# A change to a kernel

A Trainium2 kernel in raw Bass. Each change is traced through the code before it is run; then its result is given, and at the end why.

## The inputs

From the reference program:

~~~python
kernel_name = 'mk_vit_tower_d1_tok_img2048_r4_af148f'
~~~

The reference program's inputs, by name, type and shape:

~~~text
x: float32 [8, 256, 64, 2]
L0_tok_log_dt: float32 [256]
L0_tok_log_w_real: float32 [256, 64]
L0_tok_w_imag: float32 [256, 64]
L0_attn_w_q: float32 [512, 2048]
L0_attn_w_k: float32 [512, 512]
L0_attn_w_v: float32 [512, 512]
L0_attn_w_o: float32 [2048, 512]
L0_ffn_select_weight: float32 [8, 512, 8]
L0_ffn_select_mean_diff: float32 [8, 512]
L0_ffn_imp_center: float32 [8]
L0_ffn_imp_slope: float32 [8]
L0_ffn_lora_update: float32 [8, 512, 8]
L0_ffn_lora_degen: float32 [8, 512, 8]
L0_ffn_bias_w: float32 [8, 512]
L0_ffn_debias_w: float32 [8, 512]
~~~

## The kernel

This version passes the check below. Parts that the changes do not touch are left out, as marked.

~~~python
from contextlib import ExitStack
import numpy as np
import concourse.bass as bass
from concourse import mybir
F32 = mybir.dt.float32
F32R = mybir.dt.float32r
I32 = mybir.dt.int32
ALU = mybir.AluOpType
ACT = mybir.ActivationFunctionType
AX = mybir.AxisListType
P = 128
NB = 8
S = 256
# ... lines 14 to 18 left out
KC = D // P
TT = S // P
WC = HD + HD + QH * HD
NE, SE, HE = 8, 8, 8
FC = NE * SE + NE + NE * HE
MC = NE * HE + NE
LE = 8
TYPES = 3
# ... lines 27 to 32 stand in the diff
ROUND = 1.5 * 2.0 ** 23
C_COS, C_SIN, C_MASK, C_ID, C_L, C_RANK, C_ONES, C_QUARTER, C_POW = 0, 256, 512, 768, 896, 920, 928, 1056, 1057
C_ALL = 1059
def constants():
    inv = (1.0 / 10000.0 ** (np.arange(0, HD, 2) / HD)).astype(np.float32)
    ang = (np.arange(S, dtype=np.float32)[None, :] * np.concatenate([inv, inv])[:, None]).astype(np.float32)
    c = np.zeros((P, C_ALL), np.float32)
    c[:, C_COS:C_COS + S] = np.cos(ang.astype(np.float64))
    sign = np.where(np.arange(HD) < HD // 2, -1.0, 1.0)[:, None]
    c[:, C_SIN:C_SIN + S] = sign * np.sin(ang.astype(np.float64))
# ... lines 43 to 45 left out
    c[:, C_L:C_L + TYPES * LE] = np.concatenate([np.arange(8), 8 * np.arange(8), 64 * np.arange(8)])[None, :]
# ... lines 47 to 54 left out
def rope_view(j):
    if j == 0:
        return (lambda t: t[:, 0, :]), (lambda c: c), (lambda t: t[:, 0, :]), (lambda t: t[:, 0:S])
    h = slice(2 * j - 1, 2 * j + 1)
    return ((lambda t: t[:, h, :]), (lambda c: c.unsqueeze(1).to_broadcast([P, 2, S])), (lambda t: t[:, h, P:S]),
# ... lines 60 to 66 left out
def steps(engine, body):
    for g in range(NG):
        for lo, hi in RUNS[g]:
            if hi - lo == 1:
                body(g, lo, lo)
            else:
                with engine.Fori(lo, hi) as b:
                    body(g, b, lo)
# ... lines 75 to 84 left out
def tower(nc, mix_c, mix_s, log_dt, log_wr, w_im, w_qkv, w_o, w_gate, w_gmul, w_upd, centers, slopes, consts, out):
    x_dram = nc.dram_tensor("mixed", [S, NB, D], F32, kind="Internal").ap()
    top = ExitStack()
    with top:
        def sem(name):
            return top.enter_context(nc.semaphore(name))
        def sb(name, shape, dt=F32, stack=top):
            return stack.enter_context(nc.sbuf_tensor(name, shape, dt))
        banks = [top.enter_context(nc.psum_tensor(f"bank{k}", [P, 512], F32)) for k in range(4)]
        pair = top.enter_context(nc.psum_tensor("bank_pair", [P, 2, 512], F32))
# ... lines 95 to 100 stand in the diff
        raw = sb("raw", [P, 2, WC])
        cst = sb("cst", [P, C_ALL])
        cosT = cst[:, C_COS:C_COS + S]
        sinT = cst[:, C_SIN:C_SIN + S]
        mask = cst[:, C_MASK:C_MASK + 2 * P]
        ident = cst[:, C_ID:C_ID + P]
        ones = cst[:, C_ONES:C_ONES + P]
# ... lines 108 to 115 left out
        vtab = sb("vtab", [P, NQ, 2, 64], F32, mixer)
        vrot = sb("vrot", [P, NQ, 2, 64], F32, mixer)
        utab = sb("utab", [P, NQ, 2, 64], F32, mixer)
        ptab = sb("ptab", [P, NQ, 2, 64], F32, mixer)
        pa = sb("pa", [P, NQ, 2, 64], F32, mixer)
        pb = sb("pb", [P, NQ, 2, 64], F32, mixer)
        cre = sb("cre", [P, NQ, 64], F32, mixer)
        cim = sb("cim", [P, NQ, 2, 64], F32, mixer)
        early = ExitStack()
        mag = sb("mag", [P, TYPES, P, LE], F32, early)
        lg = sb("lg", [P, 2, P], F32, early)
# ... lines 127 to 130 left out
        ki = sb("ki", [P, 2, P], I32, early)
        early.close()
        bt = [sb(f"bt{k}", [P, 2, QH8, 64], F32, mixer) for k in range(2)]
        g1 = [sb(f"g1{k}", [P, 2, QH8, 64], F32, mixer) for k in range(2)]
        g2 = [sb(f"g2{k}", [P, 2, QH8, 64], F32, mixer) for k in range(2)]
        st = [sb(f"st{k}", [P, 2, QH8 // 2, 64], F32, mixer) for k in range(2)]
        raw_more = sb("raw_more", [P, 2, WC], F32, mixer)
        small = ExitStack()
        ang = sb("ang", [P, TYPES, P, LE], F32, small)
# ... lines 140 to 146 stand in the diff
        wim = sb("wim", [P, P], F32, scratch)
        rho = sb("rho", [P, P], F32, scratch)
        turn = sb("turn", [P, P], F32, scratch)
        em1 = sb("em1", [P, P], F32, scratch)
        sin1 = sb("sin1", [P, P], F32, scratch)
        cos1 = sb("cos1", [P, P], F32, scratch)
        half = sb("half", [P, P], F32, scratch)
        ar = sb("ar", [P, P], F32, scratch)
        ai = sb("ai", [P, P], F32, scratch)
        dr = sb("dr", [P, P], F32, scratch)
        ndr = sb("ndr", [P, P], F32, scratch)
        ndi = sb("ndi", [P, P], F32, scratch)
        nrm = sb("nrm", [P, P], F32, scratch)
        wsq = sb("wsq", [P, P], F32, scratch)
        t0 = sb("t0", [P, P], F32, scratch)
# ... lines 162 to 169 left out
        def carve(flat):
            views, at = {}, 0
            for name, shape in sizes.items():
                n = int(np.prod(shape))
                part = flat[:, at:at + n]
# ... lines 175 to 229 left out
            engine.wait_ge(w_lo, n + 1 - by_dve)
            if by_dve:
                engine.wait_ge(w_lo_dve, by_dve)
        def raw_turn(n):
            return sum(raw_slot(m) == raw_slot(n) for m in range(n + 1))
        cst_in, par_in, mix_in, gate_in = sem("cst_in"), sem("par_in"), sem("mix_in"), sem("gate_in")
        raw_in = [sem(f"raw_in{k}") for k in range(6)]
# ... lines 237 to 245 stand in the diff
            [sem("xd_out0"), sem("xd_out1")])
        x_first, x_second, x_third, x_rest = sem("x_first"), sem("x_second"), sem("x_third"), sem("x_rest")
        pw_done, cw_mm, cw_done = sem("pw_done"), sem("cw_mm"), sem("cw_done")
        ln_st, ln_var, ln_pool, ln_rstd, xn_ready = (
            sem("ln_stats"), sem("ln_var"), sem("ln_pool"), sem("ln_rstd"), sem("xn_ready"))
        xt_ready, xt_hi, xt_lo = sem("xt_ready"), sem("xt_hi_done"), sem("xt_lo_done")
        proj, swapped, kq_cos, rot_sin, kq_rot, kq_hi, kq_lo = (
            sem("proj_ready"), sem("swapped"), sem("kq_cos"), sem("rot_sin"), sem("kq_rotated"), sem("kq_hi_done"),
            sem("kq_lo_done"))
        s_ready, s_masked, p_exp, r_ready, p_norm = (
            sem("scores_ready"), sem("scores_masked"), sem("p_exp"), sem("rinv_ready"), sem("p_norm"))
        tr_ready, pt_hi, pt_lo = sem("tr_ready"), sem("pt_hi_done"), sem("pt_lo_done")
        vt_ready, v_hi, v_lo = sem("vt_ready"), sem("v_hi_done"), sem("v_lo_done")
        pv_ready, ot_hi, ot_lo = sem("pv_ready"), sem("ot_hi_done"), sem("ot_lo_done")
        o_ready, x_added = sem("o_ready"), sem("x_added")
        f_ready, f_read, gate, e_ready, m_ready = (
            sem("f_ready"), sem("f_read"), sem("gate_chain"), sem("gate_exp"), sem("m_ready"))
        xn_scaled, xn_added, x7_added = sem("xn_scaled"), sem("xn_added"), sem("last_xn_added")
        mt_ready, mt_done, d_ready, out_ready, stored = (
            sem("mt_ready"), sem("mt_done"), sem("d_ready"), sem("out_ready"), sem("stored"))
        block = top.enter_context(nc.Block())
        def wait_apart(engine, signal, value, slot):
            engine.wait_ge(signal, value)
            if signal in (ln_var, r_ready, gate):
                nc.gpsimd.tensor_tensor(spare[:, slot:slot + 1], cst[0:1, 0:1], cst[0:1, 0:1], ALU.add)
            else:
                nc.vector.tensor_copy(spare[:, slot:slot + 1], cst[0:1, 0:1])
        @block.sync
        def _(sp):
# ... lines 275 to 282 stand in the diff
                before = [m for m in range(n) if raw_slot(m) == raw_slot(n)]
                if before:
                    wait_split(sp, before[-1])
                elif n >= NCK:
                    sp.wait_ge(xt_ready, 2 * NB)
                src = w_qkv[g, k] if k < KC else w_o[g, k - KC]
                sp.dma_start(raw_chunk(n), src).then_inc(raw_in[raw_slot(n)], 16)
            for n in range(KC):
                load_raw(n)
            for hh in range(2):
                rows, cols = slice(hh * NS, (hh + 1) * NS), slice(hh * P, (hh + 1) * P)
                sp.dma_start(cre[rows].rearrange("p q e -> p (q e)"),
                             mix_c[0:NS, cols, :].rearrange("p h c -> p (h c)")).then_inc(mix_in, 16)
                for r in range(2):
                    sp.dma_start(cim[rows, :, r, :],
                                 mix_s[0:NS, cols, :].rearrange("p (q h) c -> p q (h c)", q=NQ)).then_inc(mix_in, 16)
            sp.dma_start(fw[:], w_gate).then_inc(gate_in, 16)
            sp.dma_start(dw[:], w_upd).then_inc(gate_in, 16)
            sp.dma_start(dbs[:], w_gmul).then_inc(gate_in, 16)
            sp.dma_start(ctr[:], centers.unsqueeze(0).to_broadcast([P, NE])).then_inc(gate_in, 16)
            sp.dma_start(slp[:], slopes.unsqueeze(0).to_broadcast([P, NE])).then_inc(gate_in, 16)
            rows = x_dram.rearrange("(hh q m t) c (a j) -> q hh (t c a) m j", hh=2, q=NQ, t=2, j=64)
            with sp.Fori(0, NQ // 2) as it:
                for s in range(2):
                    sp.wait_ge(evac, it * 2 + (s + 1))
                    for hh in range(2):
                        sp.dma_start(rows[it * 2 + s, hh], st[s][:, hh, :, :]).then_inc(xd_out[s], 16)
            for s in range(2):
                sp.wait_ge(xd_out[s], 16 * 2 * (NQ // 2))
            tokens_in = x_dram.rearrange("(t p) c d -> p t c d", t=TT)
            sp.dma_start(x[:, :, 0, :], tokens_in[:, :, 0, :]).then_inc(x_first, 16)
            sp.dma_start(x[:, :, 1, :], tokens_in[:, :, 1, :]).then_inc(x_second, 16)
            sp.dma_start(x[:, :, 2, :], tokens_in[:, :, 2, :]).then_inc(x_third, 16)
            load_raw(KC)
            load_raw(KC + 1)
            for t in range(TT):
                sp.dma_start(x[:, t, 3:NB, :], tokens_in[:, t, 3:NB, :]).then_inc(x_rest, 16)
            for n in range(KC + 2, NCK * NG):
                load_raw(n)
            with sp.Fori(0, NB) as bb:
                for t in range(TT):
                    sp.wait_ge(out_ready, bb * 2 + (t + 1))
                    sp.dma_start(out[bb, t * P:(t + 1) * P, :], x[:, t, bb, :]).then_inc(stored, 16)
            sp.wait_ge(stored, 16 * NB * TT)
        @block.gpsimd
        def _(pool):
            def split_lo(n):
                k = n % NCK
                pool.wait_ge(w_hi, n + 1)
                if k < KC:
                    hi, lo = wk[:, k, :], wl[:, k, :]
# ... lines 334 to 355 stand in the diff
                    grid(g2[s][:]),
                    cim[:, q].rearrange("p r (h c) -> p (r h) c", c=NB).unsqueeze(3).to_broadcast([P, 2 * QH8, NB, LE]),
                    pb[:, q].rearrange("p r (h a) -> p (r h) a", a=LE).unsqueeze(2).to_broadcast([P, 2 * QH8, NB, LE]),
                    ALU.mult)
                nc.gpsimd.tensor_tensor(
                    grid(g1[s][:, 1:2]),
# ... lines 362 to 375 stand in the diff
                with pool.Fori(hh * NQ // 4 or 1, (hh + 1) * NQ // 4) as it:
                    for s in range(2):
                        pool.wait_ge(mixed, it * 2 + (s - 1))
                        chunk(it * 2 + s, s)
            for n in range(KC):
                split_lo(n)
            pool.wait_ge(x_first, 16)
            def norm(m):
                rstd = norm_set(m)["rstd"]
                wait_apart(pool, ln_var, m + 1, 8)
                nc.gpsimd.tensor_scalar(rstd, norm_set(m)["mv"][:, :, 1], EPS, 1.0, ALU.add, ALU.mult).then_inc(ln_pool, 1)
                pool.wait_ge(ln_pool, m + 1)
                nc.gpsimd.tensor_tensor(rstd, rstd, cst[:, C_POW:C_POW + TT], ALU.pow).then_inc(ln_rstd, 1)
            def rotate(s, rests=True):
                for j in range(3):
                    view, table, _, _ = rope_view(j)
                    pool.wait_ge(swapped, s * 3 + (j + 1))
                    nc.gpsimd.tensor_tensor(view(sw), view(sw), table(sinT), ALU.mult).then_inc(rot_sin, 1)
                for j in range(3 if rests else 0):
                    _, _, part, flat = rope_view(j)
                    pool.wait_ge(kq_hi, s * 3 + (j + 1))
                    nc.gpsimd.tensor_tensor(flat(kl), part(kq), flat(kh).bitcast(F32), ALU.subtract).then_inc(kq_lo, 1)
# ... lines 398 to 403 left out
            def add_normed(bb):
# ... lines 405 to 410 left out
                for t in range(TT):
                    pool.wait_ge(xn_scaled, bb * 2 + (t + 1))
                    nc.gpsimd.tensor_tensor(x[:, t, bb, :], x[:, t, bb, :], normed[:, t, :], ALU.add).then_inc(xn_added, 1)
# ... lines 414 to 421 left out
            def step(g, b, at):
# ... lines 423 to 438 left out
            steps(pool, step)
# ... lines 440 to 442 left out
            add_normed(NB - 3)
            add_normed(NB - 2)
        @block.scalar
        def _(act):
            def split_hi(n):
                k = n % NCK
# ... lines 449 to 455 stand in the diff
            act.wait_ge(chain, CH_RHO)
            for k in range(TYPES):
# ... lines 458 to 469 stand in the diff
            nc.scalar.activation(half[:], ang[:, 0, :, 1], ACT.Sin, scale=TWO_PI / 2)
            nc.scalar.activation(cos1[:], rnd[:, 0, :, 1], ACT.Sin, scale=-TWO_PI,
# ... lines 472 to 477 stand in the diff
            def lefts(q, s):
                nc.scalar.activation(left[s].rearrange("p (r d e) -> p r d e", r=2, d=2),
                                     utab[:, q].unsqueeze(2).to_broadcast([P, 2, 2, 64]), ACT.Copy)
                nc.scalar.activation(left_c[s], cre[:, q, :], ACT.Copy).then_inc(left_ready, 1)
            def turn_p(k):
                qs = slice(k * HALF_Q, (k + 1) * HALF_Q)
                act.wait_ge(pa_done, 2 * k + 2)
                nc.scalar.activation(pb[:, qs, 0, :], pa[:, qs, 1, :], ACT.Copy)
                nc.scalar.activation(pb[:, qs, 1, :], pa[:, qs, 0, :], ACT.Copy, scale=-1.0).then_inc(pb_done, 1)
            def edge(q, s):
                grid = bt[s][:].rearrange("p r h (i j) -> p (r h) i j", i=LE)
                nc.scalar.activation(grid[:, :, 0, :], vtab[:, q].rearrange("p r (h j) -> p (r h) j", j=LE), ACT.Copy)
                nc.scalar.activation(grid[:, :, 1:LE, 0], utab[:, q].rearrange("p r (h i) -> p (r h) i", i=LE)[:, :, 1:LE],
                                     ACT.Copy).then_inc(edges, 1)
            def evacuate(n, s):
                for hh in range(2):
                    last = nc.scalar.activation(st[s][:, hh, :, :].rearrange("p m j -> p (m j)"),
                                                banks[2 * s + hh][:, 0:4 * 64], ACT.Copy)
                last.then_inc(evac, 1)
            act.wait_ge(u_done, 1)
            for s in range(2):
                edge(s, s)
            act.wait_ge(mix_in, 16 * 6)
            for s in range(2):
                lefts(s, s)
            turn_p(0)
            for s in range(2):
# ... lines 505 to 524 stand in the diff
                evacuate(NQ - 2 + s, s)
            act.wait_ge(cw_mm, 1)
            nc.scalar.activation(cw[:], banks[7][:, 0:FC], ACT.Copy).then_inc(cw_done, 1)
            def xt1(b):
                for q in range(2):
                    act.wait_ge(xt_ready, b * 2 + (q + 1))
                    nc.scalar.activation(xt_h[:, b, 2 * q:2 * q + 2, :].rearrange("p k s -> p (k s)"),
# ... lines 532 to 537 left out
            def swap(s, parts=range(3)):
                for j in parts:
                    view, _, _, _ = rope_view(j)
# ... lines 541 to 544 left out
                    src = banks[j][:, 0:S] if j == 0 else banks[j][:].rearrange("p (h s) -> p h s", h=2)
                    nc.scalar.activation(view(sw)[0:64], src[64:128], ACT.Copy)
                    last = nc.scalar.activation(view(sw)[64:128], src[0:64], ACT.Copy)
# ... lines 548 to 550 left out
            def round_kq(s):
                for j in range(3):
                    _, _, part, flat = rope_view(j)
# ... lines 554 to 556 left out
                    nc.scalar.activation(flat(kh), part(kq), ACT.Copy).then_inc(kq_hi, 1)
# ... lines 558 to 568 left out
            def gate_exp(bb):
                act.wait_ge(gate, bb * GATE + GATE_Z)
                z = norm_set(NB + bb)["z"]
                nc.scalar.activation(z, z, ACT.Exp, scale=-1.0).then_inc(e_ready, 1)
# ... lines 573 to 592 left out
            def step(g, b, at):
# ... lines 594 to 633 left out
        def _(dve):
            links = [0]
            def link(ins):
                links[0] += 1
                ins.then_inc(chain, 1)
                dve.wait_ge(chain, links[0])
            v = nc.vector
            def expm1_parts(xin, n):
                k, r, q, p2 = (t[:].rearrange("p a b -> p (a b)")[:, 0:n] for t in (kk, rr, qq, ki))
                link(v.tensor_scalar(xin, xin, -87.0, 88.0, ALU.max, ALU.min))
                link(v.tensor_scalar(k, xin, 1.4426950408889634, ROUND, ALU.mult, ALU.add))
                link(v.tensor_scalar(k, k, ROUND, None, ALU.subtract))
                link(v.scalar_tensor_tensor(r, k, -0.693359375, xin, ALU.mult, ALU.add))
                link(v.scalar_tensor_tensor(r, k, 2.12194440e-4, r, ALU.mult, ALU.add))
                link(v.tensor_scalar(q, r, 1.0 / 5040, None, ALU.mult))
                for c in (1.0 / 720, 1.0 / 120, 1.0 / 24, 1.0 / 6, 0.5, 1.0):
                    link(v.scalar_tensor_tensor(q, q, c, r, ALU.add, ALU.mult))
                link(v.tensor_scalar(p2, k, 127.0, 8388608.0, ALU.add, ALU.mult))
                return q, p2.bitcast(F32)
            dve.wait_ge(par_in, 64)
            flat = lg[:].rearrange("p a b -> p (a b)")
            q, p2 = expm1_parts(flat, 2 * P)
            exf = ex[:].rearrange("p a b -> p (a b)")
            link(v.tensor_tensor(exf, q, p2, ALU.mult))
            link(v.tensor_tensor(exf, exf, p2, ALU.add))
            dt, mw = ex[:, 0, :], ex[:, 1, :]
            link(v.scalar_tensor_tensor(rho[:], mw, -1.0, dt, ALU.mult, ALU.mult))
# ... lines 661 to 683 stand in the diff
            link(v.reciprocal(nrm[:], nrm[:]))
            q, p2 = expm1_parts(t0[:], P)
            link(v.tensor_tensor(em1[:], q, p2, ALU.mult))
            link(v.scalar_tensor_tensor(em1[:], p2, -1.0, em1[:], ALU.add, ALU.add))
            def times_mag(tab, k):
                m = mag[:, k].rearrange("p (q h) e -> p q (h e)", q=NQ).unsqueeze(2).to_broadcast([P, NQ, 2, 64])
                return v.tensor_tensor(tab[:], tab[:], m, ALU.mult)
# ... lines 691 to 698 stand in the diff
            link(v.scalar_tensor_tensor(ar[:], t1[:], -2.0, ar[:], ALU.mult, ALU.add))
            v.tensor_tensor(dr[:], ai[:], wim[:], ALU.mult)
            v.tensor_tensor(t1[:], ar[:], mw, ALU.mult)
            v.tensor_tensor(ndi[:], ai[:], mw, ALU.mult)
# ... lines 703 to 713 stand in the diff
                return bt[s][:].rearrange("p r h (i j) -> p (r h) i j", i=LE)[:, :, 1:LE, 1:LE]
            def grid_b(s, q, n):
                def spread(col):
                    return left[s][:, col:col + 128].rearrange("p (h i) -> p h i", i=LE)[:, :, 1:LE].unsqueeze(
                        3).to_broadcast(inner)
                def row(t):
                    return t[:, q].rearrange("p r (h j) -> p (r h) j", j=LE)[:, :, 1:LE].unsqueeze(2).to_broadcast(inner)
                dve.wait_ge(left_ready, n + 1)
                v.tensor_tensor(inside(s), spread(0), row(vtab), ALU.mult)
                if not isinstance(n, int) or n:
                    dve.wait_ge(b_ready, n)
                v.tensor_tensor(tmp_grid, spread(128), row(vrot), ALU.mult).then_inc(t2_done, 1)
            def grid_g(s, q):
                shape = [P, QH8, NB, LE]
                v.tensor_tensor(g1[s][:, 0].rearrange("p h (c a) -> p h c a", c=NB),
                                left_c[s].rearrange("p (h c) -> p h c", c=NB).unsqueeze(3).to_broadcast(shape),
                                pa[:, q, 0].rearrange("p (h a) -> p h a", a=LE).unsqueeze(2).to_broadcast(shape),
                                ALU.mult).then_inc(g1_ready, 1)
            def sum_b(s, n):
                dve.wait_ge(t2_done, n + 1)
                v.tensor_tensor(inside(s), tmp_grid, inside(s), ALU.add).then_inc(b_ready, 1)
            dve.wait_ge(rot_done, 1)
            for s in range(2):
                grid_b(s, s, s)
                sum_b(s, s)
# ... lines 739 to 748 stand in the diff
                        grid_g(s, it * 2 + s)
                        sum_b(s, it * 2 + s)
            dve.wait_ge(gate_in, 80)
            for k in range(KC):
                sel = fw[:, k, 0:NE * SE].rearrange("p (n s) -> p n s", n=NE)
                mean = fw[:, k, NE * SE:NE * SE + NE]
                upd = fw[:, k, NE * SE + NE:FC].rearrange("p (n h) -> p n h", n=NE)
                row = pw[:, k, 0:FC]
                v.tensor_tensor(row[:, 0:64].rearrange("p (n s) -> p n s", n=NE), sel,
                                mean.unsqueeze(2).to_broadcast([P, NE, SE]), ALU.mult)
                v.tensor_tensor(row[:, 64:72], mean, mean, ALU.mult)
                v.tensor_tensor(row[:, 72:FC].rearrange("p (n h) -> p n h", n=NE), upd,
                                dbs[:, k, :].unsqueeze(2).to_broadcast([P, NE, HE]), ALU.mult).then_inc(pw_done, 1)
            dve.wait_ge(x_first, 16)
            def norm_stats(src, m):
                for t in range(TT):
                    v.bn_stats(stats[:, t, :], src(t)).then_inc(ln_st, 1)
# ... lines 766 to 769 left out
            def norm_apply(src, m, second=False):
# ... lines 771 to 784 left out
            def xt_rest(b):
                for q in range(2):
                    dve.wait_ge(xt_hi, b * 2 + (q + 1))
                    v.tensor_tensor(xt_l[:, b, 2 * q:2 * q + 2, :].rearrange("p k s -> p (k s)"), banks[5 + q][:],
                                    xt_h[:, b, 2 * q:2 * q + 2, :].rearrange("p k s -> p (k s)").bitcast(F32),
                                    ALU.subtract).then_inc(xt_lo, 1)
            def rope(s, j):
                view, table, _, _ = rope_view(j)
                src = banks[j][:, 0:S] if j == 0 else banks[j][:].rearrange("p (h s) -> p h s", h=2)
                dve.wait_ge(swapped, s * 3 + (j + 1))
                v.tensor_tensor(view(kq), src, table(cosT), ALU.mult).then_inc(kq_cos, 1)
            def rope_add(s, j):
                view, _, _, _ = rope_view(j)
                dve.wait_ge(rot_sin, s * 3 + (j + 1))
                dve.wait_ge(kq_cos, s * 3 + (j + 1))
                v.tensor_tensor(view(kq), view(kq), view(sw), ALU.add).then_inc(kq_rot, 1)
            def v_rest(s):
                dve.wait_ge(v_hi, s + 1)
                v.tensor_tensor(vl[:].rearrange("p t d -> p (t d)"), banks[2][:, 0:S],
                                vh[:].rearrange("p t d -> p (t d)").bitcast(F32), ALU.subtract).then_inc(v_lo, 1)
# ... lines 805 to 817 left out
            for j in range(3):
                _, _, part, flat = rope_view(j)
                dve.wait_ge(kq_hi, j + 1)
                v.tensor_tensor(flat(kl), part(kq), flat(kh).bitcast(F32), ALU.subtract).then_inc(kq_lo, 1)
            dve.wait_ge(x_third, 16)
            norm_stats(tokens(2), 2)
            def add_output(i, b, tiles=range(TT)):
                for t in tiles:
                    dve.wait_ge(o_ready, i * 2 + (t + 1))
                    v.tensor_tensor(x[:, t, b, :], banks[3 + t][:], x[:, t, b, :], ALU.add).then_inc(x_added, 1)
            def gate_read(bb, bank=0):
# ... lines 829 to 835 left out
                v.tensor_tensor(mem["gm"], f[:, :, 72:FC], cw[:, 72:FC].unsqueeze(1).to_broadcast([P, TT, 64]),
                                ALU.subtract).then_inc(f_read, 1)
            def gate_link(bb, n):
                def then(ins):
                    n[0] += 1
                    ins.then_inc(gate, 1)
# ... lines 842 to 859 left out
            def gates(bb):
# ... lines 861 to 875 left out
                v.tensor_tensor(mm[:, :, 0:64].rearrange("p t (n h) -> p t n h", n=NE),
                                mem["gm"].rearrange("p t (n h) -> p t n h", n=NE),
                                onehot.unsqueeze(3).to_broadcast([P, TT, NE, HE]), ALU.mult).then_inc(m_ready, 1)
                assert n[0] == GATE, n
            def finish(bb, first_bank=5):
# ... lines 881 to 885 left out
                for t in range(TT):
                    dve.wait_ge(d_ready, bb * 2 + (t + 1))
                    v.scalar_tensor_tensor(x[:, t, bb, :], banks[first_bank + t][:], mem["best"][:, t:t + 1],
                                           x[:, t, bb, :], ALU.mult, ALU.add).then_inc(out_ready, 1)
            def attn_rest(i, j):
                dve.wait_ge(ot_hi, i * 2 + (j + 1))
                hs = slice(2 * j, 2 * j + 2)
                v.tensor_tensor(otl[:, hs, :].rearrange("p h s -> p (h s)"), banks[j][:],
                                oth[:, hs, :].rearrange("p h s -> p (h s)").bitcast(F32),
                                ALU.subtract).then_inc(ot_lo, 1)
            def masked_scores(i, first=False):
                for j in range(QH):
                    wait_apart(dve, s_ready, i * 4 + (j + 1), j)
                    for t, cols, m in ((0, slice(0, P), mask[:, P:2 * P]), (1, slice(P, 3 * P), mask)):
                        n = 2 * j + t
                        last = v.tensor_tensor_reduce(out=sm[:, j, cols], in0=banks[3 + j][:, cols], in1=m,
                                                      scale=-SCALE, scalar=3.0e38, op0=ALU.add, op1=ALU.min,
# ... lines 903 to 912 left out
            def probs_rest(i):
                for j in range(3):
                    dve.wait_ge(pt_hi, i * 3 + (j + 1))
                    v.tensor_tensor(ptl[:, j, :], banks[5 + j][:], pth[:, j, :].bitcast(F32),
                                    ALU.subtract).then_inc(pt_lo, 1)
            def step(g, b, at):
# ... lines 919 to 947 left out
                if not (g == 0 and at == 0):
                    add_output(i - 1, (b - 1) if at else NB - 1, (0,))
                    if g < NG - 1 and at == NB - 2:
                        n = (g + 1) * NCK + KC - 1
                        dve.wait_ge(w_hi, n + 1)
                        v.tensor_tensor(wl[:, KC - 1, :], raw_chunk(n), wk[:, KC - 1, :].bitcast(F32),
                                        ALU.subtract).then_inc(w_lo_dve, 1)
# ... lines 955 to 986 left out
            for t in range(TT):
                v.scalar_tensor_tensor(x[:, t, NB - 1, :], mem["xn"][:, t, :], mem["one_minus"][:, t:t + 1],
                                       x[:, t, NB - 1, :], ALU.mult, ALU.add).then_inc(x7_added, 1)
# ... lines 990 to 993 left out
        def _(pe):
            mmul = nc.tensor.matmul
# ... lines 996 to 1002 left out
            def chunk(s):
                for m in range(QH8 // 2):
                    for k, (g, r) in enumerate(((g1, 0), (g1, 1), (g2, 0), (g2, 1))):
                        for t in range(2):
                            for hh in range(2):
                                rows = slice(hh * NS, (hh + 1) * NS)
                                last = mmul(banks[2 * s + hh][t * 64:(t + 1) * 64, m * 64:(m + 1) * 64],
                                            g[s][rows, r, 2 * m + t, :], bt[s][rows, r, 2 * m + t, :],
                                            start=m == 0 and k == 0, stop=m == QH8 // 2 - 1 and k == 3,
                                            skip_group_check=True)
                last.then_inc(mixed, 1)
            def lead(s):
                pair = lambda t: t[s][0:NS, 0, 0:2, :].rearrange("p h e -> p (h e)")
                mmul(banks[2 * s][:, 4 * P - 2:4 * P], pair(g1), pair(bt)[:, 0:2], start=True, stop=True, skip_group_check=True)
            for s in range(2):
                pe.wait_ge(b_ready, s + 1)
                pe.wait_ge(edges, s + 1)
                pe.wait_ge(g1_ready, s + 1)
                pe.wait_ge(g2_ready, s + 1)
                chunk(s)
            with pe.Fori(1, NQ // 2) as it:
                for s in range(2):
                    pe.wait_ge(b_ready, it * 2 + (s + 1))
                    pe.wait_ge(edges, it * 2 + (s + 1))
                    pe.wait_ge(g1_ready, it * 2 + (s + 1))
                    pe.wait_ge(g2_ready, it * 2 + (s + 1))
                    pe.wait_ge(evac, it * 2 + (s - 1))
                    lead(s)
                    chunk(s)
            pe.wait_ge(pw_done, KC)
# ... lines 1033 to 1038 stand in the diff
                    for k in range(2):
                        for t in range(TT):
                            col = (2 * q + k) * P
                            last = nc.tensor.transpose(banks[first_bank + q][:, k * S + t * P:k * S + (t + 1) * P],
                                                       normed[:, t, col:col + P], ident)
                    last.then_inc(xt_ready, 1)
            def project(s, b, first, after_kv, before_last):
                def parts(c):
                    cols = slice(c * HD, (c + 1) * HD)
# ... lines 1048 to 1063 left out
            def transpose_v(s):
                pe.wait_ge(swapped, s * 3 + 3)
                pe.wait_ge(kq_cos, s * 3 + 3)
                for t in range(TT):
                    last = nc.tensor.transpose(banks[2][:, t * P:(t + 1) * P], vt[:, t * P:(t + 1) * P], ident)
                last.then_inc(vt_ready, 1)
            def gate_product(bb, bank=0):
                for t in range(TT):
                    for k in range(KC):
                        last = mmul(banks[bank][:, t * S:t * S + FC], xnt[:, k, t * P:(t + 1) * P], fw[:, k, :],
                                    start=k == 0, stop=k == KC - 1)
                last.then_inc(f_ready, 1)
            def update_rows(bb):
                pe.wait_ge(m_ready, bb + 1)
                for t in range(TT):
                    last = nc.tensor.transpose(banks[7][0:MC, t * P:(t + 1) * P], norm_set(NB + bb)["mm"][:, t, :], ident)
                last.then_inc(mt_ready, 1)
            def update_product(bb, first_bank=5):
                pe.wait_ge(mt_done, bb + 1)
                for t in range(TT):
                    mmul(banks[first_bank + t][:], mt[:, t * P:(t + 1) * P], dw[:], start=True, stop=True).then_inc(d_ready, 1)
            def out_product(i):
                for t in range(TT):
                    parts = [(oth[:, h, t * P:(t + 1) * P], otl[:, h, t * P:(t + 1) * P], woh[:, h, :], wol[:, h, :])
                             for h in range(QH)]
                    split_product(banks[3 + t][:], parts).then_inc(o_ready, 1)
            pe.wait_ge(cst_in, 16)
            def first_tokens(b):
                pe.wait_ge(xn_ready, b + 1)
                if b:
# ... lines 1094 to 1099 stand in the diff
            transpose_v(0)
            def scores(i, g, at):
                pe.wait_ge(kq_lo, i * 3 + 2)
                for j in range(QH):
                    if j == 0 and (g or at > 1):
                        pe.wait_ge(x_added, i * 2 - 2)
                    if j == 2:
# ... lines 1107 to 1112 left out
                    mmul(bank[:, 0:P], kq[:, 1 + j, 0:P], kq[:, 0, 0:P], start=True, stop=True, skip_group_check=True)
                    qs = slice(S + j * P, S + (j + 1) * P)
                    split_product(bank[:, P:3 * P], [(kh[:, qs], kl[:, qs], kh[:, 0:S], kl[:, 0:S])]).then_inc(s_ready, 1)
            def transpose_probs(i):
                for j in range(2):
                    pe.wait_ge(p_norm, i * 4 + (2 * j + 2))
                    for h in range(2):
                        for t in range(2):
                            last = nc.tensor.transpose(banks[5 + j][:, h * S + t * P:h * S + (t + 1) * P],
                                                       sm[:, 2 * j + h, t * P:(t + 1) * P], ident)
                    last.then_inc(tr_ready, 1)
                for h in range(QH):
                    last = nc.tensor.transpose(banks[7][:, h * P:(h + 1) * P], sm[:, h, 2 * P:3 * P], ident)
# ... lines 1126 to 1136 left out
            def step(g, b, at):
# ... lines 1138 to 1259 left out
~~~

## The check

Each version is built for the chip and then run in the instruction-level simulator with its race detector on. The run must end, and the outputs must be finite and agree with the reference within bounds. A version can fail by a data race, a semaphore race, a deadlock, NaN or inf, wrong values, a read of memory that it has not written, or a refusal by the build. The simulator fills memory that was never written with NaN and refuses most reads of bytes that still belong to an earlier tile. The race detector takes semaphore waits and drains, with what follows from them, as order. Queue order serves between TensorE's matmuls and transposes, except in the row-tile case below; on another engine it does not order a compute instruction's write after an earlier compute instruction's read, whatever the distance. It also counts as data races, when nothing orders them, two engines on one PSUM bank and 32-partition quadrant, reads included; two matmuls from different row tiles of one tiling mode into one bank and quadrant; and two Pool instructions in which different Q7 cores both read or both write the same 16 partitions, the cores being counted from each operand's start partition. A wait on an engine's compute instruction covers its earlier compute instructions. Most reads of SBUF or PSUM bytes last written under another tensor's name are refused, padding included.

## Change 1, to the kernel above

~~~diff
--- before.py
+++ after.py
@@ -27,6 +27,7 @@
 NQ = 16
 QH8 = P // NQ
 HALF_Q = NQ // 2
+TURN_AT = 3
 EPS = 1e-5
 SCALE = float(HD) ** -0.5
 MASKED = -1e30
@@ -95,6 +96,7 @@
         banks += [pair[:, k, :] for k in range(2)]
         banks += [top.enter_context(nc.psum_tensor(f"bank{k}", [P, 512], F32)) for k in range(6, 8)]
         tmp = pair[:].rearrange("p r e -> p (r e)")
+        d_rest = [tmp[:, 1024 - (k + 1) * 64:1024 - k * 64] for k in range(3)]
         x = sb("x", [P, TT, NB, D])
         wk = sb("w_hi", [P, KC, WC], F32R)
         wl = sb("w_lo", [P, KC, WC], F32R)
@@ -140,7 +142,7 @@
         rnd = sb("rnd", [P, TYPES, P, LE], F32, small)
         small.close()
         prods = ExitStack()
-        pq = [sb(f"pq{k}", [P, HALF_Q, 64], F32, prods) for k in range(4)]
+        pq = [sb(f"pq{k}", [P, HALF_Q, 64], F32, prods) for k in range(2)]
         prods.close()
         scratch = ExitStack()
         hold = [sb(f"hold{k}", [P, TYPES, P, LE], F32, scratch) for k in range(2)]
@@ -237,9 +239,9 @@
         w_hi, w_lo, w_lo_dve = sem("w_hi_done"), sem("w_lo_done"), sem("w_lo_dve_done")
         chain = sem("dve_chain")
         mag_ready, ang_ready, trig_ready = sem("mag_ready"), sem("angles_ready"), sem("trig_ready")
-        v_done, u_done, rot_done = sem("v_table"), sem("u_table"), sem("rotated_v")
-        d_poles, p_mag, p_prod, pa_done, pb_done = (
-            sem("d_of_poles"), sem("p_times_mag"), sem("p_products"), sem("pa_ready"), sem("pb_ready"))
+        abs_done, v_done, u_done, rot_done = sem("abs_done"), sem("v_table"), sem("u_table"), sem("rotated_v")
+        p_mag, p_prod, pa_done, pb_done = (
+            sem("p_times_mag"), sem("p_products"), sem("pa_ready"), sem("pb_ready"))
         left_ready, t2_done = sem("left_ready"), sem("t2_done")
         b_ready, edges, g1_ready, g2_ready, mixed, evac, xd_out = (
             sem("b_ready"), sem("b_edges"), sem("g1_ready"), sem("g2_ready"), sem("mixed_ready"), sem("evacuated"),
@@ -275,8 +277,6 @@
             for hh in range(2):
                 sp.dma_start(lg[hh * NS:(hh + 1) * NS, 0, :],
                              log_dt[hh * P:(hh + 1) * P].unsqueeze(0).to_broadcast([NS, P])).then_inc(par_in, 16)
-            sp.dma_start(lg[:, 1, :], log_wr).then_inc(par_in, 16)
-            sp.dma_start(wim[:], w_im).then_inc(par_in, 16)
             sp.dma_start(cst[:], consts).then_inc(cst_in, 16)
             def load_raw(n):
                 g, k = divmod(n, NCK)
@@ -334,22 +334,6 @@
                 else:
                     hi, lo = woh[:, k - KC, :], wol[:, k - KC, :]
                 nc.gpsimd.tensor_tensor(lo, raw_chunk(n), hi.bitcast(F32), ALU.subtract).then_inc(w_lo, 1)
-            def per_pole(t, half_q):
-                return t[:, half_q * HALF_Q * QH8:(half_q + 1) * HALF_Q * QH8].rearrange(
-                    "p (q h) -> p q h", q=HALF_Q).unsqueeze(3).to_broadcast([P, HALF_Q, QH8, LE])
-            def p_times_d(k):
-                qs = slice(k * HALF_Q, (k + 1) * HALF_Q)
-                re, im = (ptab[:, qs, r, :].rearrange("p q (h e) -> p q h e", h=QH8) for r in range(2))
-                grid = lambda t: t[:].rearrange("p q (h e) -> p q h e", h=QH8)
-                if k:
-                    pool.wait_ge(pa_done, 2 * k)
-                nc.gpsimd.tensor_tensor(grid(pq[0]), re, per_pole(dr, k), ALU.mult).then_inc(p_prod, 1)
-                nc.gpsimd.tensor_tensor(grid(pq[1]), im, per_pole(ndi, k), ALU.mult).then_inc(p_prod, 1)
-                nc.gpsimd.tensor_tensor(grid(pq[2]), re, per_pole(ndi, k), ALU.mult).then_inc(p_prod, 1)
-                nc.gpsimd.tensor_tensor(grid(pq[3]), im, per_pole(ndr, k), ALU.mult).then_inc(p_prod, 1)
-                pool.wait_ge(p_prod, 4 * k + 4)
-                nc.gpsimd.tensor_tensor(pa[:, qs, 0, :], pq[0][:], pq[1][:], ALU.add).then_inc(pa_done, 1)
-                nc.gpsimd.tensor_tensor(pa[:, qs, 1, :], pq[2][:], pq[3][:], ALU.add).then_inc(pa_done, 1)
             def chunk(q, s):
                 grid = lambda t: t.rearrange("p r h (c a) -> p (r h) c a", c=NB)
                 nc.gpsimd.tensor_tensor(
@@ -362,14 +346,10 @@
                     cre[:, q].rearrange("p (h c) -> p h c", c=NB).unsqueeze(3).to_broadcast([P, QH8, NB, LE]),
                     pa[:, q, 1].rearrange("p (h a) -> p h a", a=LE).unsqueeze(2).to_broadcast([P, QH8, NB, LE]),
                     ALU.mult).then_inc(g2_ready, 1)
-            pool.wait_ge(p_mag, 1)
-            pool.wait_ge(d_poles, 3)
-            p_times_d(0)
             pool.wait_ge(mix_in, 16 * 6)
             pool.wait_ge(pb_done, 1)
             for s in range(2):
                 chunk(s, s)
-            p_times_d(1)
             for hh in range(2):
                 if hh:
                     pool.wait_ge(pb_done, 2)
@@ -449,7 +429,9 @@
                 act.wait_ge(raw_in[raw_slot(n)], 16 * raw_turn(n))
                 dst = wk[:, k, :] if k < KC else woh[:, k - KC, :]
                 nc.scalar.activation(dst, raw_chunk(n), ACT.Copy).then_inc(w_hi, 1)
-            for n in range(KC):
+            nc.scalar.dma_start(lg[:, 1, :], log_wr).then_inc(par_in, 16)
+            nc.scalar.dma_start(wim[:], w_im).then_inc(par_in, 16)
+            for n in range(2):
                 split_hi(n)
             TWO_PI = 6.283185
             levels = [e * LE ** k for k in range(TYPES) for e in range(LE)]
@@ -458,12 +440,15 @@
                 for e in range(LE):
                     last = nc.scalar.activation(mag[:, k, :, e], rho[:], ACT.Exp, scale=float(levels[k * LE + e]))
                 last.then_inc(mag_ready, 1)
+            UNIT = [TWO_PI * LE ** k for k in range(TYPES)]
             def trig(k, dst):
-                act.wait_ge(ang_ready, 1 if k < 2 else 2)
+                act.wait_ge(ang_ready, k + 1)
                 f = ang[:, k].rearrange("p (q h) e -> p q (h e)", q=NQ)
                 a = rnd[:, k].rearrange("p (q h) e -> p q (h e)", q=NQ)
-                nc.scalar.activation(dst[:, :, 1, :], f, ACT.Sin, scale=TWO_PI)
-                nc.scalar.activation(dst[:, :, 0, :], a, ACT.Sin, scale=-TWO_PI,
+                nc.scalar.activation(dst[:, :, 1, :], f, ACT.Sin, scale=UNIT[k])
+                nc.scalar.activation(rnd[:, k], ang[:, k], ACT.Abs).then_inc(abs_done, 1)
+                act.wait_ge(abs_done, k + 1)
+                nc.scalar.activation(dst[:, :, 0, :], a, ACT.Sin, scale=-UNIT[k],
                                      bias=cst[:, C_QUARTER:C_QUARTER + 1]).then_inc(trig_ready, 1)
             trig(0, vtab)
             nc.scalar.activation(sin1[:], ang[:, 0, :, 1], ACT.Sin, scale=TWO_PI)
@@ -472,6 +457,8 @@
                                  bias=cst[:, C_QUARTER:C_QUARTER + 1]).then_inc(trig_ready, 1)
             trig(1, utab)
             trig(2, ptab)
+            for n in range(2, KC):
+                split_hi(n)
             act.wait_ge(v_done, 1)
             nc.scalar.activation(vrot[:, :, 0, :], vtab[:, :, 1, :], ACT.Copy, scale=-1.0)
             nc.scalar.activation(vrot[:, :, 1, :], vtab[:, :, 0, :], ACT.Copy).then_inc(rot_done, 1)
@@ -505,20 +492,21 @@
                 act.wait_ge(b_ready, s + 1)
                 act.wait_ge(g1_ready, s + 1)
                 lefts(2 + s, s)
-            turn_p(1)
-            for s in range(2):
                 act.wait_ge(mixed, s + 1)
                 edge(2 + s, s)
                 evacuate(s, s)
-            with act.Fori(1, NQ // 2 - 1) as it:
-                for s in range(2):
-                    act.wait_ge(b_ready, it * 2 + (s + 1))
-                    act.wait_ge(g1_ready, it * 2 + (s + 1))
-                    lefts(it * 2 + (s + 2), s)
-                    act.wait_ge(mixed, it * 2 + (s + 1))
-                    edge(it * 2 + (s + 2), s)
-                    act.wait_ge(xd_out[s], it * 32)
-                    evacuate(it * 2 + s, s)
+            for lo, hi in ((1, TURN_AT), (TURN_AT, NQ // 2 - 1)):
+                if lo == TURN_AT:
+                    turn_p(1)
+                with act.Fori(lo, hi) as it:
+                    for s in range(2):
+                        act.wait_ge(b_ready, it * 2 + (s + 1))
+                        act.wait_ge(g1_ready, it * 2 + (s + 1))
+                        lefts(it * 2 + (s + 2), s)
+                        act.wait_ge(mixed, it * 2 + (s + 1))
+                        edge(it * 2 + (s + 2), s)
+                        act.wait_ge(xd_out[s], it * 32)
+                        evacuate(it * 2 + s, s)
             for s in range(2):
                 act.wait_ge(mixed, NQ - 1 + s)
                 act.wait_ge(xd_out[s], (NQ // 2 - 1) * 32)
@@ -661,23 +649,19 @@
             assert links[0] == CH_RHO, links
             link(v.tensor_tensor(turn[:], wim[:], dt, ALU.mult))
             link(v.tensor_scalar(turn[:], turn[:], 0.15915494309189535, None, ALU.mult))
-            def angles(ks):
-                n = ks.stop - ks.start
-                lv = cst[:, C_L + ks.start * LE:C_L + ks.stop * LE].rearrange("p (k e) -> p k e", k=n)
-                dst, whole = ang[:, ks], rnd[:, ks]
-                flat = lambda t: t.rearrange("p k h e -> p (k h e)")
-                for k in range(n):
-                    ins = v.tensor_tensor(dst[:, k], turn[:].unsqueeze(2).to_broadcast([P, P, LE]),
-                                          lv[:, k].unsqueeze(1).to_broadcast([P, P, LE]), ALU.mult)
-                link(ins)
-                link(v.tensor_scalar(flat(whole), flat(dst), ROUND, ROUND, ALU.add, ALU.subtract))
-                link(v.tensor_tensor(flat(dst), flat(dst), flat(whole), ALU.subtract))
-                link(v.tensor_scalar(flat(whole).bitcast(I32), flat(dst).bitcast(I32), 0x7FFFFFFF, None, ALU.bitwise_and))
-            dve.wait_ge(cst_in, 16)
-            angles(slice(0, 2))
-            v.tensor_copy(t0[:], rho[:]).then_inc(ang_ready, 1)
-            angles(slice(2, 3))
-            v.tensor_tensor(nrm[:], mw, mw, ALU.mult).then_inc(ang_ready, 1)
+            flat = lambda t: t.rearrange("p h e -> p (h e)")
+            def reduce_angles(k, src):
+                step = ROUND / LE ** k
+                link(v.tensor_scalar(flat(rnd[:, k]), flat(src), step, step, ALU.add, ALU.subtract))
+                v.tensor_tensor(flat(ang[:, k]), flat(src), flat(rnd[:, k]), ALU.subtract).then_inc(ang_ready, 1)
+                dve.wait_ge(ang_ready, k + 1)
+            lv = cst[:, C_L:C_L + LE]
+            link(v.tensor_tensor(ang[:, 0], turn[:].unsqueeze(2).to_broadcast([P, P, LE]),
+                                 lv.unsqueeze(1).to_broadcast([P, P, LE]), ALU.mult))
+            for k in range(TYPES):
+                reduce_angles(k, ang[:, max(k - 1, 0)])
+            v.tensor_copy(t0[:], rho[:])
+            v.tensor_tensor(nrm[:], mw, mw, ALU.mult)
             link(v.tensor_tensor(wsq[:], wim[:], wim[:], ALU.mult))
             link(v.tensor_tensor(nrm[:], nrm[:], wsq[:], ALU.add))
             link(v.tensor_scalar(nrm[:], nrm[:], 0.5, None, ALU.mult))
@@ -691,8 +675,7 @@
             dve.wait_ge(mag_ready, 3)
             dve.wait_ge(trig_ready, 1)
             times_mag(vtab, 0).then_inc(v_done, 1)
-            dve.wait_ge(trig_ready, 3)
-            times_mag(utab, 1).then_inc(u_done, 1)
+            dve.wait_ge(trig_ready, 2)
             link(v.tensor_tensor(t1[:], half[:], half[:], ALU.mult))
             v.scalar_tensor_tensor(ai[:], em1[:], 1.0, sin1[:], ALU.add, ALU.mult)
             link(v.tensor_tensor(ar[:], em1[:], cos1[:], ALU.mult))
@@ -703,11 +686,34 @@
             link(v.tensor_tensor(t2[:], ar[:], wim[:], ALU.mult))
             v.tensor_tensor(dr[:], dr[:], t1[:], ALU.subtract)
             link(v.tensor_tensor(ndi[:], ndi[:], t2[:], ALU.add))
-            v.tensor_tensor(ndi[:], ndi[:], nrm[:], ALU.mult).then_inc(d_poles, 1)
-            v.scalar_tensor_tensor(ndr[:], dr[:], -1.0, nrm[:], ALU.mult, ALU.mult).then_inc(d_poles, 1)
-            v.tensor_tensor(dr[:], dr[:], nrm[:], ALU.mult).then_inc(d_poles, 1)
+            v.tensor_tensor(ndi[:], ndi[:], nrm[:], ALU.mult)
+            v.scalar_tensor_tensor(ndr[:], dr[:], -1.0, nrm[:], ALU.mult, ALU.mult)
+            link(v.tensor_tensor(dr[:], dr[:], nrm[:], ALU.mult))
+            rest = slice(HALF_Q * QH8, P)
+            for k, d in enumerate((dr, ndi, ndr)):
+                last = v.tensor_copy(d_rest[k], d[:, rest])
+            link(last)
+            dve.wait_ge(trig_ready, 3)
+            times_mag(utab, 1).then_inc(u_done, 1)
             dve.wait_ge(trig_ready, 4)
             times_mag(ptab, 2).then_inc(p_mag, 1)
+            def p_times_d(k):
+                qs = slice(k * HALF_Q, (k + 1) * HALF_Q)
+                grid = lambda t: t.rearrange("p q (h e) -> p q h e", h=QH8)
+                spread = lambda t: t.rearrange("p (q h) -> p q h", q=HALF_Q).unsqueeze(3).to_broadcast(
+                    [P, HALF_Q, QH8, LE])
+                re, im = grid(ptab[:, qs, 0, :]), grid(ptab[:, qs, 1, :])
+                d_re, nd_im, nd_re = d_rest if k else [d[:, 0:HALF_Q * QH8] for d in (dr, ndi, ndr)]
+                other = banks[4].rearrange("p (q e) -> p q e", q=HALF_Q)
+                for r, (a, b) in enumerate(((d_re, nd_im), (nd_im, nd_re))):
+                    v.tensor_tensor(grid(pq[r][:]), re, spread(a), ALU.mult)
+                    v.tensor_tensor(grid(other), im, spread(b), ALU.mult).then_inc(p_prod, 1)
+                    dve.wait_ge(p_prod, 2 * k + r + 1)
+                    v.tensor_tensor(pa[:, qs, r, :], other, pq[r][:], ALU.add).then_inc(pa_done, 1)
+                    if r == 0:
+                        dve.wait_ge(pa_done, 2 * k + 1)
+            dve.wait_ge(p_mag, 1)
+            p_times_d(0)
             inner = [P, 2 * QH8, LE - 1, LE - 1]
             tmp_grid = tmp[:, 0:2 * QH8 * (LE - 1) ** 2].rearrange("p (h i j) -> p h i j", i=LE - 1, j=LE - 1)
             def inside(s):
@@ -739,10 +745,12 @@
             dve.wait_ge(pa_done, 2)
             for s in range(2):
                 grid_g(s, s)
-            for hh in range(2):
-                if hh:
+            for lo, hi in ((1, TURN_AT), (TURN_AT, NQ // 2)):
+                if lo == TURN_AT:
+                    dve.wait_ge(b_ready, 2 * TURN_AT)
+                    p_times_d(1)
                     dve.wait_ge(pa_done, 4)
-                with dve.Fori(hh * NQ // 4 or 1, (hh + 1) * NQ // 4) as it:
+                with dve.Fori(lo, hi) as it:
                     for s in range(2):
                         dve.wait_ge(mixed, it * 2 + (s - 1))
                         grid_b(s, it * 2 + s, it * 2 + s)
@@ -1033,6 +1041,11 @@
             for k in range(KC):
                 last = mmul(banks[7][:, 0:FC], ones[:], pw[:, k, 0:FC], start=k == 0, stop=k == KC - 1)
             last.then_inc(cw_mm, 1)
+            def keep_warm(count):
+                for _ in range(count):
+                    mmul(banks[0][:], ident, cst[:, 0:512], start=True, stop=True)
+            pe.wait_ge(evac, NQ)
+            keep_warm(5)
             def transpose_tokens(m, first_bank=5):
                 normed = norm_set(m)["xn"]
                 for q in range(2):
@@ -1094,6 +1107,7 @@
                     pe.wait_ge(xt_lo, 2 * b)
                 transpose_tokens(b)
             first_tokens(0)
+            keep_warm(1)
             wait_split(pe, KC - 1)
             pe.wait_ge(xt_lo, 2)
             project(0, 0, True, lambda: None, lambda: first_tokens(1))
~~~

### Trace

1. Hunks in order.
- `TURN_AT = 3` is added.
- `d_rest[k]` are PSUM views of `tmp`: columns 960:1024, 896:960 and 832:896, all in `banks[5]`.
- `pq` shrinks from 4 tiles to 2.
- Semaphore `abs_done` is added and `d_poles` removed.
- SP loses the loads of `lg[:, 1, :]` and `wim`.
- Pool loses `p_times_d`, its calls, and its waits on `p_mag` and `d_poles`.
- ACT issues the two `par_in` loads; `split_hi` runs for n = 0, 1 early and 2..KC-1 after `trig(2)`.
- `trig(k)` waits `ang_ready >= k+1`, scales by `UNIT[k]`, and writes `rnd[:, k]` with Abs.
- ACT: `turn_p(1)` moves to before trip 3; `lefts`, `edge` and `evacuate` are merged per s.
- DVE: `angles` becomes `reduce_angles`; the line `dve.wait_ge(cst_in, 16)` is removed; `lv` reads `cst`.
- DVE: `times_mag(utab)` moves later; a wait `trig_ready >= 2` is added.
- DVE: copies into `d_rest`; `p_times_d` on DVE with `banks[4]` as scratch.
- DVE loop is split at trip 3 with `p_times_d(1)`.
- PE: `keep_warm` matmuls into `banks[0]`, behind `evac >= NQ`.

2. The read of `cst` on DVE. The writer is `sp.dma_start(cst[:], consts).then_inc(cst_in, 16)`. The old DVE stream had `dve.wait_ge(cst_in, 16)` directly before `angles(slice(0, 2))`, and the diff removes that line. The new reader is `link(v.tensor_tensor(ang[:, 0], turn..., lv...))` with `lv = cst[:, C_L:C_L + LE]`, columns 896:904. Does any earlier DVE wait order this read after the load? The DVE stream is printed from its start to this line: `dve.wait_ge(par_in, 64)` and the `chain` waits inside `link`, nothing else. `chain` is incremented only by DVE instructions, so it carries nothing about `cst`.

3. Does `par_in >= 64` imply the `cst` load? The increments are two `log_dt` loads from SP and two loads from ACT, 4 × 16 = 64, so the count matches the wait. On SP, the `cst` load is issued after the two `par_in` loads. The ACT loads are ACT's first instructions shown, with no `cst_in` wait in front. The Trainium skill, page "DMA: Bandwidth & Descriptors", states that completion is not FIFO per issuing engine and that only a DMA's own full increment shows its data has landed. So `par_in` says nothing about `cst`. The read of `cst[:, 896:904]` has no semaphore order to the DMA write on any schedule.

4. In what form does it fail? About 25 linked DVE instructions on [128, 256] tiles lie between `par_in >= 64` and the read, each with a semaphore round trip. The `cst` load is 1059 × 4 = 4236 bytes a partition, about 530 KiB, and it is now third in SP's stream, ahead of the `raw` loads. It most probably lands before the read, so the read finds written bytes and no NaN. What is left is an unordered DMA write and engine read of the same SBUF bytes, which is a data race. A later landing would turn it into a read of unwritten memory.

5. The same removal reaches ACT. `bias=cst[:, C_QUARTER:C_QUARTER + 1]` in `trig` was covered through `ang_ready`, which followed DVE's `cst_in` wait. ACT's printed waits are `raw_in`, `chain`, `ang_ready` and `abs_done`. `raw_in` belongs to later SP DMAs, which by step 3 do not cover `cst`. This is a second unordered read, after the first in program flow.

6. Angles. `ang_ready` counts 1, 2, 3 for k = 0, 1, 2. For k=0, source and destination are both `ang[:, 0]`, in place. For k=1 DVE reads `ang[:, 0]` and writes `rnd[:, 1]` and `ang[:, 1]`, while ACT reads `ang[:, 0]` and writes `rnd[:, 0]`: reads against reads, disjoint writes. ACT's Abs into `rnd[:, k]` follows DVE's read of it through `ang_ready >= k+1`. The Sin that reads it waits `abs_done >= k+1`; `cos1` reads `rnd[:, 0, :, 1]` after that same wait. Values: `step = ROUND/8` rounds to multiples of 1/8, leaving at most 1/16, times 2π·8 gives at most π. For k=2 the bound is 1/128 × 2π·64 = π. The arguments stay in range.

7. `trig_ready` counts: vtab 1, cos1 2, utab 3, ptab 4. `half`, `sin1` and `cos1` are read after `>= 2`, which covers ACT's earlier instructions. `times_mag(utab)` waits 3 and `times_mag(ptab)` waits 4. All are met.

8. `p_times_d(0)` on DVE. `dve.wait_ge(p_mag, 1)` covers all earlier DVE work, the `d_rest` copies included. With r=0, `p_prod` goes to 1 and the wait is 1, `pa_done` goes to 1 and the wait is 1, which closes the rewrite of `other` after its read. With r=1, `p_prod` is 2 and `pa_done` 2. `other` is 8 × 64 = 512 fp32, one bank. The next write to `banks[4]` is `tmp_grid`, 16 × 49 = 784 columns over banks 4 and 5, clear of `d_rest` at 832 and up. Does it follow the last read of `other`? `grid_b` first waits `rot_done` and `left_ready`, neither of which follows `pa_done >= 2`: ACT runs `lefts` before `turn_p(0)`, and n=0 skips the `b_ready` wait. `dve.wait_ge(pa_done, 2)` stands only after both `grid_b` calls. So the write of `tmp_grid` after the `pa` add's read of `banks[4]` rests on queue order alone, which the check does not accept on DVE. This is a further race, later than step 3.

9. `p_times_d(1)`. `b_ready >= 6` covers `sum_b` for n=5, the last reader of `tmp_grid`. For r=0, `grid(other) = im * spread(d_rest[1])` has one PSUM input, which is legal, and so does the add. `p_prod` reaches 3 and 4, `pa_done` 3 and 4, and the closing wait on 4 orders the next `tmp_grid` write. `pq` is opened and closed before `scratch`, so it overlaps `hold[0]`; the carved views such as `left` come from left-out lines, so their overlap with `pq` cannot be settled here.

10. Deadlock at trip 3. ACT's `turn_p(1)` waits `pa_done >= 4`. DVE reaches it after trip 2, which needs `left_ready` 6 (ACT trip 1) and `mixed` 4. PE chunks 2 and 3 need `evac` 1 and 2 from ACT's prologue. Pool needs `pb_done >= 2` only at trip 4, q=8. No cycle forms.

11. `keep_warm`. `evac >= 16` covers ACT's last read of `banks[0]`; the moving operand is 512 columns into one bank. Its `cst` read precedes `pe.wait_ge(cst_in, 16)` in PE's stream, and the chain through `evac` no longer holds DVE's `cst_in` wait, so it is open in the same way.

12. Weighing. The missing `cst_in` wait of steps 2 and 3 is met first and exists on every schedule; the load very likely lands in time, so it should show as a race, with an unwritten read the less likely form. The `banks[4]` write-after-read of step 8 is a second race behind it. The forecast is a data race.

Verdict before the run: it fails with a data race (chance of passing: 4 in 100).

### Result

The version failed with a data race.

~~~text
RaceCondition: Single-core race (core 0)
READ(cst) without proper synchronization with prior op WRITE(cst) that updates cst_in to 16, but this READ only waited on cst_in >= 0. The prior op is SDMA packets on HWDGE queue of SP (qSPDynamicHW) engines 0,1,2,3,4,5,6,7,8,9,10,11,12,13,14,15 (#2 on engine 0).
Prior Instruction I-54 :  SP DMACopy out=[dt.float32@cst_set:[[1059, 128], [1, 1059]]] in=[dt.float32@in_consts_set:[[1059, 128], [1, 1059]]] queue=qSPDynamicHW mode=Copy oob_is_err=True cce_op=AluOpType.bypass single_packet=False ant_dge_precooked=True  update:S[cst_in]+=16
Current Instruction I-2525 : DVE TensorTensor wait:S[dve_chain]>=18 out=[dt.float32@ang_set:[[3072, 128], [1, 1024]]] in=[dt.float32@turn_set:[[128, 128], [1, 128], [0, 8]], dt.float32@cst_set+896:[[1059, 128], [0, 128], [1, 8]]] op=AluOpType.mult  update:S[dve_chain]++1
~~~

## Trying a fix

Steps 2 and 3 found this fault: I-54 is the `consts` load that takes `cst_in` to 16, and I-2525 is the DVE product reading `cst+896`, which waited on `dve_chain` 18 but `cst_in` 0. Restoring the wait also orders step 5's read; step 8's `banks[4]` slip is mended too.

~~~diff
--- before.py
+++ after.py
@@ -656,4 +656,5 @@
                 v.tensor_tensor(flat(ang[:, k]), flat(src), flat(rnd[:, k]), ALU.subtract).then_inc(ang_ready, 1)
                 dve.wait_ge(ang_ready, k + 1)
+            dve.wait_ge(cst_in, 16)
             lv = cst[:, C_L:C_L + LE]
             link(v.tensor_tensor(ang[:, 0], turn[:].unsqueeze(2).to_broadcast([P, P, LE]),
@@ -715,4 +716,5 @@
             dve.wait_ge(p_mag, 1)
             p_times_d(0)
+            dve.wait_ge(pa_done, 2)
             inner = [P, 2 * QH8, LE - 1, LE - 1]
             tmp_grid = tmp[:, 0:2 * QH8 * (LE - 1) ** 2].rearrange("p (h i j) -> p h i j", i=LE - 1, j=LE - 1)
@@ -743,5 +745,4 @@
                 grid_b(s, s, s)
                 sum_b(s, s)
-            dve.wait_ge(pa_done, 2)
             for s in range(2):
                 grid_g(s, s)
~~~

The wait puts the whole `cst` load before DVE's product; ACT inherits that order through `ang_ready`, and PE through `evac`. The moved `pa_done` wait counts two DVE additions already issued, so it cannot deadlock, and it closes the read of `banks[4]` before `tmp_grid` is written. No count or space changes. The remaining risk is an overlap of `pq` at the later `p_times_d(1)` with a view carved in left-out lines. A pass is likelier than not. Chance of passing: 77 in 100.

The patched version passed the check.

The pass confirms that the two waits together satisfy the check; the patched version was not run on a chip. The patch cures the fault and keeps the change. The moved `pa_done` wait is not proven by itself, as no run tested either wait alone. It gives up only the freedom of DVE's first `grid_b` to start before the last `pa` addition finishes. The overlap with `pq` feared in the forecast rested on left-out lines.

## Why change 1 failed

The rule comes from the check and the message: only semaphore waits and drains, with what follows from them, order a read after a DMA write. The old kernel had `dve.wait_ge(cst_in, 16)` before `angles(slice(0, 2))`, and ACT's reads inherited it through `ang_ready`.

A chip is exposed too: the Trainium skill, page "DMA: Bandwidth & Descriptors", states that only the full increment of 16 means all data has landed. A late load would give stale multipliers; how often was not run.

The trace in hindsight. The forecast was right. Steps 2 and 3 decided it and named the reported pair. Step 4 is false in "About 25 linked DVE instructions on [128, 256] tiles": there are 18, the last three on [128, 128]. Its "most probably lands before the read" was a timing guess; the result settles the form as a race. Steps 5 and 11 assume, from step 3's "only a DMA's own full increment", that later SP loads do not cover `cst`; no run shows those races, and the assumption is too broad: the Trainium skill, page "DMA: Bandwidth & Descriptors", states that an SDMA engine's increment lands only after that engine's earlier writes, so the full count of a later SP load on all 16 engines can cover `cst`. Step 8's race was not reported, though the patched version adds the order it found missing. Step 9 left `pq` against the left-out views open; the patched version raised nothing there.

To carry over. When a change rewrites a block of one engine's stream, list every `wait_ge` among the removed lines and find, for each DMA-loaded buffer that the new lines read, the wait on that load's semaphore or on an increment that is ordered after the load has landed. When work moves onto an engine with shared scratch, check that a wait orders the next write to the scratch after its last read.
